# Offsetting three semaphores by one and peeling the first mask load so that no wait has a threshold of zero

A Trainium2 kernel in raw Bass, reviewed for correctness before it was run.

## The reference

~~~python
import numpy as np
import jax
import jax.numpy as jnp
def _softmax(x, axis=-1):
    return jax.nn.softmax(x, axis=axis)
def _gelu(x):
    return jax.nn.gelu(x, approximate=True)
def _silu(x):
    return jax.nn.silu(x)
def _sigmoid(x):
    return jax.nn.sigmoid(x)
def _layernorm(x, axis=-1, eps=1e-05):
    m = jnp.mean(x, axis=axis, keepdims=True)
    v = jnp.var(x, axis=axis, keepdims=True)
    return (x - m) / jnp.sqrt(v + eps)
def _scatter_add(tgt, idx, src, axis=0):
    return tgt.at[idx].add(src)
def _segment_sum(src, seg, n):
    return jax.ops.segment_sum(src, seg, n)
kernel_name = 'mk_adj_ffn_d1_adj_r2_58df77'
def setup_inputs(seed: int=0):
    np.random.seed(seed)
    _w = jnp.asarray
    def _rec_inputs():
        import jax
        import jax.numpy as jnp
        _gk = jax.random.key(seed)
        x = -0.001003 + 1 * jax.random.normal(jax.random.fold_in(_gk, 1), (3327, 256), jnp.float32)
        _a = jax.random.bernoulli(jax.random.fold_in(_gk, 2), 0.00961827, (3327, 3327))
        _a = jnp.logical_or(_a, jnp.eye(3327, dtype=bool))
        _af = _a.astype(jnp.float32)
        adj = _af
        return (x, adj)
    x, adj = _rec_inputs()
    def _L0_gnn_setup():
        import jax, jax.numpy as jnp
        import numpy as np
        N, F, H = (1536, 256, 4)
        D = F // H
        ALPHA = 0.5
        EPS = 1e-06
        def _batchnorm(x, gamma, beta):
            m = jnp.mean(x, axis=0)
            v = jnp.var(x, axis=0)
            return (x - m) * jax.lax.rsqrt(v + EPS) * gamma + beta
        def _masked_softmax(scores, mask):
            s = jnp.where(mask, scores, -jnp.inf)
            att = jax.nn.softmax(s, axis=-1)
            return jnp.where(mask, att, 0.0)
        def _mlp_block(x, Wm, bm, g, b):
            h = jax.nn.elu(x @ Wm.T + bm) + x
            return _batchnorm(h, g, b)
        key = jax.random.key(seed)
        ks = jax.random.split(key, 12)
        X = jax.random.normal(ks[0], (N, F), dtype=jnp.float32)
        eye = jnp.eye(N, dtype=jnp.float32)
        local = (jax.random.uniform(ks[1], (N, N)) < 32.0 / N).astype(jnp.float32)
        local = jnp.clip(local + eye, 0.0, 1.0)
        longr = (jax.random.uniform(ks[2], (N, N)) < 16.0 / N).astype(jnp.float32)
        longr = jnp.clip(longr + eye, 0.0, 1.0)
        W = jax.random.normal(ks[3], (H, D, D), dtype=jnp.float32) * 0.1
        V = jax.random.normal(ks[4], (H, 2, D, 1), dtype=jnp.float32) * 0.1
        return {'X': X, 'local_pattern': local, 'long_range_pattern': longr, 'W': W, 'V': V, 'enc_bn_gamma': jnp.ones((F,), jnp.float32), 'enc_bn_beta': jnp.zeros((F,), jnp.float32), 'enc_mlp_W': jax.random.normal(ks[5], (F, F), dtype=jnp.float32) * 0.02, 'enc_mlp_b': jnp.zeros((F,), jnp.float32), 'enc_mlp_bn_gamma': jnp.ones((F,), jnp.float32), 'enc_mlp_bn_beta': jnp.zeros((F,), jnp.float32), 'dec_mlp_W': jax.random.normal(ks[6], (F, F), dtype=jnp.float32) * 0.02, 'dec_mlp_b': jnp.zeros((F,), jnp.float32), 'dec_mlp_bn_gamma': jnp.ones((F,), jnp.float32), 'dec_mlp_bn_beta': jnp.zeros((F,), jnp.float32)}
    _L0_gnn_all = _L0_gnn_setup()
    _L0_gnn_in = {k: v for k, v in _L0_gnn_all.items() if k in ('W', 'V', 'enc_bn_gamma', 'enc_bn_beta', 'enc_mlp_W', 'enc_mlp_b', 'enc_mlp_bn_gamma', 'enc_mlp_bn_beta', 'dec_mlp_W', 'dec_mlp_b', 'dec_mlp_bn_gamma', 'dec_mlp_bn_beta')}
    del _L0_gnn_all
    def _L0_ffn_setup():
        import jax, jax.numpy as jnp
        import numpy as np
        D_MODEL = 256
        N_EXPERTS = 8
        D_FF = 1024
        TOP_K = 2
        B, S = (2, 1024)
        key = jax.random.key(seed)
        ks = jax.random.split(key, 4)
        init = lambda k, shape, fan_in: jax.random.normal(k, shape, jnp.float32) / np.float32(np.sqrt(fan_in))
        return {'x': jax.random.normal(ks[0], (B, S, D_MODEL), jnp.float32), 'Wg': init(ks[1], (D_MODEL, N_EXPERTS), D_MODEL), 'bg': jnp.zeros((N_EXPERTS,), jnp.float32), 'W1': init(ks[2], (N_EXPERTS, D_MODEL, D_FF), D_MODEL), 'b1': jnp.zeros((N_EXPERTS, D_FF), jnp.float32), 'W2': init(ks[3], (N_EXPERTS, D_FF, D_MODEL), D_FF), 'b2': jnp.zeros((N_EXPERTS, D_MODEL), jnp.float32)}
    _L0_ffn_all = _L0_ffn_setup()
    _L0_ffn_in = {k: v for k, v in _L0_ffn_all.items() if k in ('Wg', 'bg', 'W1', 'b1', 'W2', 'b2')}
    del _L0_ffn_all
    return {'x': x, 'adj': adj, 'L0_gnn_W': _L0_gnn_in['W'], 'L0_gnn_V': _L0_gnn_in['V'], 'L0_gnn_enc_bn_gamma': _L0_gnn_in['enc_bn_gamma'], 'L0_gnn_enc_bn_beta': _L0_gnn_in['enc_bn_beta'], 'L0_gnn_enc_mlp_W': _L0_gnn_in['enc_mlp_W'], 'L0_gnn_enc_mlp_b': _L0_gnn_in['enc_mlp_b'], 'L0_gnn_enc_mlp_bn_gamma': _L0_gnn_in['enc_mlp_bn_gamma'], 'L0_gnn_enc_mlp_bn_beta': _L0_gnn_in['enc_mlp_bn_beta'], 'L0_gnn_dec_mlp_W': _L0_gnn_in['dec_mlp_W'], 'L0_gnn_dec_mlp_b': _L0_gnn_in['dec_mlp_b'], 'L0_gnn_dec_mlp_bn_gamma': _L0_gnn_in['dec_mlp_bn_gamma'], 'L0_gnn_dec_mlp_bn_beta': _L0_gnn_in['dec_mlp_bn_beta'], 'L0_ffn_Wg': _L0_ffn_in['Wg'], 'L0_ffn_bg': _L0_ffn_in['bg'], 'L0_ffn_W1': _L0_ffn_in['W1'], 'L0_ffn_b1': _L0_ffn_in['b1'], 'L0_ffn_W2': _L0_ffn_in['W2'], 'L0_ffn_b2': _L0_ffn_in['b2']}
def reference(x, adj, L0_gnn_W, L0_gnn_V, L0_gnn_enc_bn_gamma, L0_gnn_enc_bn_beta, L0_gnn_enc_mlp_W, L0_gnn_enc_mlp_b, L0_gnn_enc_mlp_bn_gamma, L0_gnn_enc_mlp_bn_beta, L0_gnn_dec_mlp_W, L0_gnn_dec_mlp_b, L0_gnn_dec_mlp_bn_gamma, L0_gnn_dec_mlp_bn_beta, L0_ffn_Wg, L0_ffn_bg, L0_ffn_W1, L0_ffn_b1, L0_ffn_W2, L0_ffn_b2):
    import jax
    import jax.numpy as jnp
    def _L0_gnn_ref(X, local_pattern, long_range_pattern, W, V, enc_bn_gamma, enc_bn_beta, enc_mlp_W, enc_mlp_b, enc_mlp_bn_gamma, enc_mlp_bn_beta, dec_mlp_W, dec_mlp_b, dec_mlp_bn_gamma, dec_mlp_bn_beta):
        import jax, jax.numpy as jnp
        import numpy as np
        N, F, H = (1536, 256, 4)
        D = F // H
        ALPHA = 0.5
        EPS = 1e-06
        def _batchnorm(x, gamma, beta):
            m = jnp.mean(x, axis=0)
            v = jnp.var(x, axis=0)
            return (x - m) * jax.lax.rsqrt(v + EPS) * gamma + beta
        def _masked_softmax(scores, mask):
            s = jnp.where(mask, scores, -jnp.inf)
            att = jax.nn.softmax(s, axis=-1)
            return jnp.where(mask, att, 0.0)
        def _mlp_block(x, Wm, bm, g, b):
            h = jax.nn.elu(x @ Wm.T + bm) + x
            return _batchnorm(h, g, b)
        n = X.shape[0]
        Xh = X.reshape(n, H, D).transpose(1, 0, 2)
        Xw = jnp.einsum('hnd,hde->hne', Xh, W)
        f1 = jnp.einsum('hnd,hd->hn', Xw, V[:, 0, :, 0])
        f2 = jnp.einsum('hnd,hd->hn', Xw, V[:, 1, :, 0])
        sig = jax.nn.sigmoid(f1[:, :, None] + f2[:, None, :])
        lmask = (local_pattern != 0)[None]
        gmask = (long_range_pattern != 0)[None]
        local_att = _masked_softmax(local_pattern[None] * sig, lmask)
        long_att = _masked_softmax(long_range_pattern[None] * sig, gmask)
        att = ALPHA * long_att + (1.0 - ALPHA) * local_att
        Xa = jnp.einsum('hij,hjd->hid', att, Xw)
        Xc = Xa.transpose(1, 0, 2).reshape(n, F)
        Xn = _batchnorm(Xc, enc_bn_gamma, enc_bn_beta)
        emb = _mlp_block(Xn, enc_mlp_W, enc_mlp_b, enc_mlp_bn_gamma, enc_mlp_bn_beta)
        Yh = emb.reshape(n, H, D).transpose(1, 0, 2)
        Y = jnp.einsum('hij,hjd->hid', att, Yh)
        Y = jnp.einsum('hnd,hed->hne', Y, W)
        Yc = Y.transpose(1, 0, 2).reshape(n, F)
        Yc = jax.nn.elu(Yc)
        out = _mlp_block(Yc, dec_mlp_W, dec_mlp_b, dec_mlp_bn_gamma, dec_mlp_bn_beta)
        return out
    def _L0_ffn_ref(x, Wg, bg, W1, b1, W2, b2):
        import jax, jax.numpy as jnp
        import numpy as np
        D_MODEL = 256
        N_EXPERTS = 8
        D_FF = 1024
        TOP_K = 2
        B, S = (2, 1024)
        b, s, d = x.shape
        xt = x.reshape(-1, d)
        logits = xt @ Wg + bg
        probs = jax.nn.softmax(logits, axis=-1)
        top_p, top_i = jax.lax.top_k(probs, TOP_K)
        top_p = top_p / top_p.sum(axis=-1, keepdims=True)
        T = xt.shape[0]
        combine = jnp.zeros((T, N_EXPERTS), x.dtype).at[jnp.arange(T)[:, None], top_i].add(top_p)
        h = jax.nn.relu(jnp.einsum('td,edf->etf', xt, W1) + b1[:, None, :])
        y = jnp.einsum('etf,efd->etd', h, W2) + b2[:, None, :]
        out = jnp.einsum('te,etd->td', combine, y)
        return out.reshape(b, s, d)
    x = x + _L0_gnn_ref(_layernorm(x, axis=-1), adj, adj, L0_gnn_W, L0_gnn_V, L0_gnn_enc_bn_gamma, L0_gnn_enc_bn_beta, L0_gnn_enc_mlp_W, L0_gnn_enc_mlp_b, L0_gnn_enc_mlp_bn_gamma, L0_gnn_enc_mlp_bn_beta, L0_gnn_dec_mlp_W, L0_gnn_dec_mlp_b, L0_gnn_dec_mlp_bn_gamma, L0_gnn_dec_mlp_bn_beta)
    x = x + _L0_ffn_ref(_layernorm(x, axis=-1)[None], L0_ffn_Wg, L0_ffn_bg, L0_ffn_W1, L0_ffn_b1, L0_ffn_W2, L0_ffn_b2)[0]
    return x
_drawn_inputs = setup_inputs
def setup_inputs(seed=0):
    import zlib
    import numpy as np
    out = dict(_drawn_inputs(seed))
    spreads = {'L0_gnn_enc_bn_gamma': (1.0, 0.2),
     'L0_gnn_enc_bn_beta': (0.0, 1.396),
     'L0_gnn_enc_mlp_b': (0.0, 0.34),
     'L0_gnn_enc_mlp_bn_gamma': (1.0, 0.2),
     'L0_gnn_enc_mlp_bn_beta': (0.0, 0.1),
     'L0_gnn_dec_mlp_b': (0.0, 0.1),
     'L0_gnn_dec_mlp_bn_gamma': (1.0, 0.2),
     'L0_gnn_dec_mlp_bn_beta': (0.0, 0.1),
     'L0_ffn_bg': (0.0, 0.1),
     'L0_ffn_b1': (0.0, 0.1),
     'L0_ffn_b2': (0.0, 0.1)}
    factors = {}
    for name, (base, spread) in spreads.items():
        noise = np.random.default_rng([zlib.crc32(name.encode()), seed]).standard_normal(out[name].shape)
        drawn = base * np.exp(spread * noise) if base else spread * noise
        out[name] = jnp.asarray(drawn.astype(out[name].dtype))
    for name, factor in factors.items():
        out[name] = (out[name] * factor).astype(out[name].dtype)
    return out
~~~

## The kernel before

This version passed the check below.

~~~python
from contextlib import ExitStack
import concourse.bass as bass
from concourse import mybir
F32 = mybir.dt.float32
U8 = mybir.dt.uint8
U32 = mybir.dt.uint32
ALU = mybir.AluOpType
ACT = mybir.ActivationFunctionType
P = 128
N = 3327
T = -(-N // P)
NP = T * P
F = 256
KT = F // P
H = 4
D = F // H
HALF = NP // 2
NB = 4
BLK = HALF // NB
BLOCKS = 2 * NB
PASSES = 4
E = 8
FF = 1024
FT = FF // P
TB = 2
FB = T // TB
LN_EPS = 1e-5
BN_EPS = 1e-6
TINY = 1e-30
AHEAD = 2
def build(nc, x, adj_t, w, wt, v, enc_g, enc_b, emw_t, emb, em_g, em_b, dmw_t, dmb, dm_g, dm_b,
          wg, bg, w1, b1, w2, b2, out):
    xw_dram = nc.dram_tensor("xw_scratch", [NP, F], F32, kind="Internal").ap()
    f1_dram = nc.dram_tensor("f1_scratch", [H, NP], F32, kind="Internal").ap()
    inv_dram = nc.dram_tensor("inv_scratch", [2 * PASSES, 2, HALF], F32, kind="Internal").ap()
    with ExitStack() as ctx:
        def sb(name, shape, dt=F32, scope=ctx):
            return scope.enter_context(nc.sbuf_tensor(name, shape, dt))
        def sem(name):
            return ctx.enter_context(nc.semaphore(name))
        ident = sb("ident", [P, P])
        w_bd = sb("w_bd", [P, KT, P])
        wt_bd = sb("wt_bd", [P, KT, P])
        v_bd = sb("v_bd", [P, KT, 2 * H])
        wv = sb("wv", [P, KT, 2 * H])
        emw_sb = sb("emw_sb", [P, KT, F])
        dmw_sb = sb("dmw_sb", [P, KT, F])
        vecs = sb("vecs", [P, 8, KT])
        ENC_G, ENC_B, EMB, EM_G, EM_B, DMB, DM_G, DM_B = range(8)
        bg_sb = sb("bg_sb", [P, E])
        wg_sb = sb("wg_sb", [P, KT, E])
        b1_sb = sb("b1_sb", [P, E, FT])
        b2_sb = sb("b2_sb", [E, F])
        f2h = sb("f2h", [P, T * H])
        stats = sb("stats", [P, T, 6])
        mv = sb("mv", [P, T, 2])
        rstd = sb("rstd", [P, T])
        bnst = sb("bnst", [P, KT, BLOCKS, 6])
        bnmv = sb("bnmv", [P, KT, 2])
        bnsc = sb("bnsc", [P, KT, 4])
        den = sb("den", [P, 2 * HALF // P])
        eiota = sb("eiota", [P, E], U32)
        eidx = sb("eidx", [P, E])
        comb_t = sb("comb_t", [E, P * 2])
        buf_s = sb("buf_s", [P, 2, NP])
        buf_p = sb("buf_p", [P, 2, NP])
        buf_e = sb("buf_e", [P, 2, NP])
        xc = sb("xc", [P, KT, NP])
        stage = sb("stage", [P, 2, 3 * D])
        with ExitStack() as attn:
            mask = sb("mask", [P, T, HALF], U8, attn)
            f1b = sb("f1b", [P, 2, 2, HALF], F32, attn)
            raw = sb("raw", [P, 2, HALF], F32, attn)
            invb = sb("invb", [P, HALF], F32, attn)
        x1 = sb("x1", [P, T, F])
        w1_sb = sb("w1_sb", [P, 2, KT, FF])
        w2_sb = sb("w2_sb", [P, 2, FT, F])
        h_sb = sb("h_sb", [P, FT, TB * P])
        logits = sb("logits", [P, T, E])
        top = sb("top", [P, T, 8])
        topi = sb("topi", [P, T, 8], U32)
        topf = sb("topf", [P, T, 2])
        gate = sb("gate", [P, T, 4])
        hot = sb("hot", [P, 2, T, E])
        comb = sb("comb", [P, T, E])
        ps = ctx.enter_context(nc.psum_tensor("ps", [P, 8, 512], F32))
        x_loaded = [sem(f"x_loaded{i}") for i in range(2)]
        consts_loaded = sem("consts_loaded")
        zeroed = sem("zeroed")
        ident_made = sem("ident_made")
        wv_made = sem("wv_made")
        wv_copied = sem("wv_copied")
        dve_step = sem("dve_step")
        var_ready = sem("var_ready")
        std_ready = sem("std_ready")
        ln_done = sem("ln_done")
        tr_done = sem("tr_done")
        tr_copied = sem("tr_copied")
        xw_done = sem("xw_done")
        xw_copied = sem("xw_copied")
        f1_done = sem("f1_done")
        f1_copied = sem("f1_copied")
        f1_stored = sem("f1_stored")
        xw_stored = sem("xw_stored")
        f1b_loaded = [sem(f"f1b_loaded{i}") for i in range(2)]
        stage_loaded = [sem(f"stage_loaded{i}") for i in range(2)]
        mask_loaded = [sem(f"mask_loaded{i}") for i in range(2)]
        tanh_done = sem("tanh_done")
        exp_done = sem("exp_done")
        masked = sem("masked")
        multiplied = sem("multiplied")
        e_free = sem("e_free")
        bank_done = sem("bank_done")
        raw_copied = sem("raw_copied")
        den_moved = sem("den_moved")
        inv_ready = sem("inv_ready")
        inv_stored = sem("inv_stored")
        inv_spread = sem("inv_spread")
        xc_ready = sem("xc_ready")
        bn_applied = sem("bn_applied")
        z_done = sem("z_done")
        elu_exp = sem("elu_exp")
        elu_relu = sem("elu_relu")
        h_done = sem("h_done")
        emb_done = sem("emb_done")
        et_done = sem("et_done")
        et_copied = sem("et_copied")
        emb_stored = sem("emb_stored")
        res_loaded = sem("res_loaded")
        ot_done = sem("ot_done")
        x1_done = sem("x1_done")
        ln2_done = sem("ln2_done")
        tr2_done = sem("tr2_done")
        tr2_copied = sem("tr2_copied")
        lg_done = sem("lg_done")
        gate_exp = sem("gate_exp")
        gate_in = sem("gate_in")
        comb_done = sem("comb_done")
        ct_done = sem("ct_done")
        ct_copied = sem("ct_copied")
        b2_done = sem("b2_done")
        b2_added = sem("b2_added")
        w_loaded = [sem(f"w_loaded{i}") for i in range(2)]
        up_done = sem("up_done")
        relu_done = sem("relu_done")
        down_done = sem("down_done")
        y_added = sem("y_added")
        out_stored = sem("out_stored")
        NCONST = 0
        xtm = buf_s[:, :, :].rearrange("p a n -> p (a n)").rearrange("p (t f) -> p t f", f=F)
        ptm = buf_p[:, :, :].rearrange("p a n -> p (a n)").rearrange("p (t f) -> p t f", f=F)
        f1row = raw[0:H, :, :].rearrange("p a n -> p (a n)")
        x_tm = x.rearrange("(t p) f -> p t f", p=P)
        T0 = T // 2
        consts = []
        for h in range(H):
            q = slice((h % 2) * D, (h % 2) * D + D)
            consts.append((w_bd[q, h // 2, q], w[h]))
            consts.append((wt_bd[q, h // 2, q], wt[h]))
            for k in range(2):
                consts.append((v_bd[q, h // 2, H * k + h:H * k + h + 1], v[h, k]))
        for n, a in enumerate((enc_g, enc_b, emb, em_g, em_b, dmb, dm_g, dm_b)):
            consts.append((vecs[:, n, :], a.rearrange("(t p) -> p t", p=P)))
        consts += [(emw_sb[:, :, :], emw_t.rearrange("(t p) o -> p t o", p=P)),
                   (dmw_sb[:, :, :], dmw_t.rearrange("(t p) o -> p t o", p=P)),
                   (wg_sb[:, :, :], wg.rearrange("(t p) e -> p t e", p=P)),
                   (b1_sb[:, :, :], b1.rearrange("e (t p) -> p e t", p=P)),
                   (b2_sb[:, :], b2),
                   (bg_sb[:, :], bg.rearrange("(a e) -> a e", a=1).to_broadcast([P, E]))]
        ALL_CONSTS = 16 * len(consts)
        STEPS = T * PASSES
        UNITS = KT * BLOCKS
        block = ctx.enter_context(nc.Block())
        @block.sync
        def _(sp):
            for i in range(2):
                sp.dma_start(xtm[:, i * T0:(i + 1) * T0, :], x_tm[:, i * T0:(i + 1) * T0, :]).then_inc(x_loaded[i], 16)
            sp.wait_ge(zeroed, 3)
            with nc.allow_non_contiguous_dma(reason="small vectors"):
                for dst, src in consts:
                    sp.dma_start(dst, src).then_inc(consts_loaded, 16)
            sp.wait_ge(xw_copied, T)
            sp.dma_start(xw_dram.rearrange("(t p) f -> p t f", p=P), ptm).then_inc(xw_stored, 16)
            sp.wait_ge(f1_copied, BLOCKS)
            sp.dma_start(f1_dram, f1row).then_inc(f1_stored, 16)
            def load_f1(gp):
                half, pair = gp % PASSES // 2, gp % 2
                if gp >= 2:
                    sp.wait_ge(tanh_done, 2 * T * (gp - 1))
                src = f1_dram[2 * pair:2 * pair + 2, half * HALF:(half + 1) * HALF]
                sp.dma_start(f1b[:, gp % 2, :, :], src.rearrange("(a h) n -> a h n", a=1).to_broadcast([P, 2, HALF])) \
                    .then_inc(f1b_loaded[gp % 2], 16)
            sp.wait_ge(f1_stored, 16)
            load_f1(0)
            sp.wait_ge(xw_stored, 16)
            for gp in range(2 * PASSES):
                pair = gp % 2
                if gp + 1 < 2 * PASSES:
                    load_f1(gp + 1)
                if gp == PASSES:
                    sp.wait_ge(emb_stored, 16)
                with sp.Fori(0, T // 2) as t:
                    for s in range(2):
                        sp.wait_ge(e_free, gp * T + t * 2 + s + 1)
                        sp.dma_start(
                            stage[:, s, :].rearrange("p (c d) -> p c d", d=D)[:, 0:3:2, :],
                            xw_dram[bass.ds(t * (2 * P) + s * P, P), pair * P:(pair + 1) * P]
                            .rearrange("p (c d) -> p c d", d=D)).then_inc(stage_loaded[s], 16)
                if gp == PASSES - 1:
                    sp.wait_ge(et_copied, T // 2)
                    sp.dma_start(xw_dram.rearrange("(t p) f -> p t f", p=P), xtm).then_inc(emb_stored, 16)
            sp.wait_ge(masked, 2 * STEPS + AHEAD)
            sp.wait_ge(xc_ready, 4 * PASSES)
            sp.dma_start(x1[:, :, :], x_tm).then_inc(res_loaded, 16)
            def load_expert(e, s):
                sp.dma_start(w1_sb[:, s, :, :], w1[bass.ds(e, 1)].rearrange("a (t p) f -> p (a t) f", p=P)).then_inc(w_loaded[s], 16)
                sp.dma_start(w2_sb[:, s, :, :], w2[bass.ds(e, 1)].rearrange("a (t p) f -> p (a t) f", p=P)).then_inc(w_loaded[s], 16)
            load_expert(0, 0)
            load_expert(1, 1)
            with sp.Fori(1, E // 2) as e2:
                for s in range(2):
                    sp.wait_ge(down_done, e2 * (2 * FB) + (s - 1) * FB)
                    load_expert(e2 * 2 + s, s)
            sp.wait_ge(y_added, E * FB)
            sp.dma_start(out[0:(T - 1) * P, :].rearrange("(t p) f -> p t f", p=P), x1[:, 0:T - 1, :]).then_inc(out_stored, 16)
            sp.dma_start(out[(T - 1) * P:N, :], x1[0:N - (T - 1) * P, T - 1, :]).then_inc(out_stored, 16)
            sp.wait_ge(out_stored, 32)
        @block.gpsimd
        def _(pool):
            nc.gpsimd.memset(w_bd[:, :, :], 0.0).then_inc(zeroed, 1)
            nc.gpsimd.memset(wt_bd[:, :, :], 0.0).then_inc(zeroed, 1)
            nc.gpsimd.memset(v_bd[:, :, :], 0.0).then_inc(zeroed, 1)
            nc.gpsimd.memset(ident[:, :], 0.0).then_inc(zeroed, 1)
            nc.gpsimd.memset(stage[:, :, :], 1.0).then_inc(zeroed, 1)
            nc.gpsimd.iota(eiota[:, :], [[1, E]], base=0, channel_multiplier=0).then_inc(zeroed, 1)
            pool.wait_ge(zeroed, 6)
            nc.gpsimd.tensor_copy(eidx[:, :], eiota[:, :]).then_inc(ident_made, 1)
            nc.gpsimd.affine_select(out=ident[:, :], in_=ident[:, :], compare_op=ALU.not_equal, fill=1.0,
                                    base=0, pattern=[[-1, P]], channel_multiplier=1).then_inc(ident_made, 1)
            def load_masks(count, half, after):
                with pool.Fori(0, T // 2) as t:
                    for s in range(2):
                        if after is not None:
                            pool.wait_ge(masked, t * 2 + (after + s + 1 + AHEAD))
                        pool.wait_ge(mask_loaded[s], (t + count * (T // 2)) * 16)
                        pool.dma_start(mask[:, bass.ds(t * 2 + s, 1), :].rearrange("p a n -> p (a n)"),
                                       adj_t[bass.ds(t * (2 * P) + s * P, P), half * HALF:(half + 1) * HALF]) \
                            .then_inc(mask_loaded[s], 16)
            def spread_inverse(gp):
                pool.wait_ge(raw_copied, 2 * NB * (gp + 1))
                for h in range(2):
                    row = D * (1 - h)
                    pool.dma_start(den[:, h * (HALF // P):(h + 1) * (HALF // P)],
                                   raw[row:row + 1, h, :]).then_inc(den_moved, 16)
                pool.wait_ge(inv_ready, gp + 1)
                for h in range(2):
                    pool.dma_start(inv_dram[gp, h].rearrange("(p c) -> p c", p=P),
                                   den[:, h * (HALF // P):(h + 1) * (HALF // P)]).then_inc(inv_stored, 16)
                pool.wait_ge(inv_stored, 32 * (gp + 1))
                for h in range(2):
                    pool.dma_start(invb[h * D:(h + 1) * D, :],
                                   inv_dram[gp, h:h + 1].to_broadcast([D, HALF])).then_inc(inv_spread, 16)
            load_masks(0, 0, None)
            for gp in range(2 * PASSES):
                if gp:
                    spread_inverse(gp - 1)
                if gp % 2 and gp + 1 < 2 * PASSES:
                    load_masks((gp + 1) // 2, (gp // 2 + 1) % 2, gp * T)
            spread_inverse(2 * PASSES - 1)
        @block.scalar
        def _(act):
            act.wait_ge(var_ready, 1)
            nc.scalar.activation(rstd[:, :], rstd[:, :], ACT.Sqrt).then_inc(std_ready, 1)
            def copy_transposed(t, done, copied, dst):
                act.wait_ge(done, t + 1)
                nc.scalar.activation(dst[:, :, t * P:(t + 1) * P],
                                     ps[:, t % 4, 0:F].rearrange("p (k n) -> p k n", k=KT), ACT.Copy).then_inc(copied, 1)
            for t in range(T):
                copy_transposed(t, tr_done, tr_copied, buf_e)
            for b in range(BLOCKS):
                act.wait_ge(f1_done, b + 1)
                nc.scalar.activation(f1row[:, b * BLK:(b + 1) * BLK], ps[0:H, b % 4, 0:BLK], ACT.Copy).then_inc(f1_copied, 1)
            def tanh(gp, jt, s):
                act.wait_ge(exp_done, (jt + (gp * T - 1)) if gp or not isinstance(jt, int) or jt else 0)
                for h in range(2):
                    col = jt * H + (gp % 2) * 2 + h
                    nc.scalar.activation(buf_s[:, s, h * HALF:(h + 1) * HALF], f1b[:, gp % 2, h, :], ACT.Tanh,
                                         bias=f2h[:, bass.ds(col, 1)], scale=0.5).then_inc(tanh_done, 1)
            def exp(step, s):
                act.wait_ge(tanh_done, step * 2 + 2)
                act.wait_ge(masked, step + 1)
                nc.scalar.activation(buf_p[:, s, :], buf_s[:, s, :], ACT.Exp, scale=0.5).then_inc(exp_done, 1)
            def attention(a):
                for q in range(PASSES):
                    gp = a * PASSES + q
                    g0 = gp * T
                    act.wait_ge(f1b_loaded[gp % 2], 16 * (gp // 2 + 1))
                    tanh(gp, 0, 0)
                    with act.Fori(0, T // 2 - 1) as t:
                        tanh(gp, t * 2 + 1, 1)
                        exp(t * 2 + g0, 0)
                        tanh(gp, t * 2 + 2, 0)
                        exp(t * 2 + (g0 + 1), 1)
                    tanh(gp, T - 1, 1)
                    exp(g0 + T - 2, 0)
                    exp(g0 + T - 1, 1)
            def bn_sqrt(n):
                act.wait_ge(var_ready, n + 1)
                nc.scalar.activation(bnsc[:, :, 0], bnsc[:, :, 0], ACT.Sqrt).then_inc(std_ready, 1)
            def elu_parts(base, bias):
                for u in range(UNITS):
                    m, b = u // BLOCKS, u % BLOCKS
                    cols = slice(b * BLK, (b + 1) * BLK)
                    act.wait_ge(z_done, base + u + 1)
                    z = ps[:, u % 8, 0:BLK]
                    bb = 0.0 if bias is None else vecs[:, bias, m:m + 1]
                    nc.scalar.activation(buf_s[:, m, cols], z, ACT.Exp, bias=bb).then_inc(elu_exp, 1)
                    nc.scalar.activation(buf_p[:, m, cols], z, ACT.Relu, bias=bb).then_inc(elu_relu, 1)
            act.wait_ge(xw_copied, T)
            act.wait_ge(xw_stored, 16)
            attention(0)
            bn_sqrt(1)
            elu_parts(0, EMB)
            bn_sqrt(2)
            for t in range(T // 2):
                act.wait_ge(et_done, t + 1)
                nc.scalar.activation(xtm[:, 2 * t:2 * t + 2, :], ps[:, t % 8, :].rearrange("p (t f) -> p t f", f=F),
                                     ACT.Copy).then_inc(et_copied, 1)
            act.wait_ge(emb_stored, 16)
            attention(1)
            elu_parts(UNITS, None)
            elu_parts(2 * UNITS, DMB)
            bn_sqrt(3)
            act.wait_ge(var_ready, 5)
            nc.scalar.activation(rstd[:, :], rstd[:, :], ACT.Sqrt).then_inc(std_ready, 1)
            for t in range(T):
                copy_transposed(t, tr2_done, tr2_copied, buf_e)
            act.wait_ge(gate_in, 1)
            nc.scalar.activation(gate[:, :, 1], gate[:, :, 0], ACT.Exp).then_inc(gate_exp, 1)
            with act.Fori(0, E) as e:
                with act.Fori(0, FB) as n:
                    for f in range(FT):
                        act.wait_ge(up_done, e * (FB * FT) + n * FT + (f // 2 * 2 + 2))
                        if f == 0:
                            act.wait_ge(down_done, e * FB + n)
                        nc.scalar.activation(h_sb[:, f, :], ps[:, f // 2, (f % 2) * 256:(f % 2) * 256 + 256], ACT.Relu,
                                             bias=b1_sb[:, bass.ds(e, 1), f:f + 1].rearrange("p a b -> p (a b)")).then_inc(relu_done, 1)
        @block.vector
        def _(dve):
            steps = [0]
            def link(ins):
                steps[0] += 1
                ins.then_inc(dve_step, 1)
                dve.wait_ge(dve_step, steps[0])
            dve.sem_inc(masked, AHEAD)
            dve.wait_ge(consts_loaded, ALL_CONSTS)
            dve.wait_ge(ident_made, 2)
            def layer_norm(src, dst, n, done, loaded):
                for t in range(T):
                    if loaded is not None and t % T0 == 0:
                        dve.wait_ge(loaded[t // T0], 16)
                    last = nc.vector.bn_stats(stats[:, t, :], src[:, t, :])
                link(last)
                for t in range(T):
                    last = nc.vector.bn_aggr(mv[:, t, :], stats[:, t, :])
                link(last)
                nc.vector.tensor_scalar(rstd[:, :], mv[:, :, 1], LN_EPS, None, ALU.add).then_inc(var_ready, 1)
                dve.wait_ge(std_ready, n)
                link(nc.vector.reciprocal(rstd[:, :], rstd[:, :]))
                for t in range(T):
                    nc.vector.tensor_scalar(dst[:, t, :], src[:, t, :], mv[:, t, 0:1], rstd[:, t:t + 1],
                                            ALU.subtract, ALU.mult).then_inc(done, 1)
            layer_norm(xtm, xtm, 1, ln_done, x_loaded)
            dve.wait_ge(wv_made, 1)
            nc.vector.tensor_copy(wv[:, :, :], ps[:, 7, 0:KT * 2 * H].rearrange("p (k c) -> p k c", k=KT)).then_inc(wv_copied, 1)
            for t in range(T):
                dve.wait_ge(xw_done, t + 1)
                nc.vector.tensor_copy(ptm[:, t, :], ps[:, 4 + t % 3, 0:F])
                nc.vector.tensor_scalar(f2h[:, t * H:(t + 1) * H], ps[:, 4 + t % 3, F:F + H], 0.5, None, ALU.mult).then_inc(xw_copied, 1)
            def mask_steps(gp, t0, t1):
                with dve.Fori(t0, t1) as t:
                    for s in range(2):
                        dve.wait_ge(exp_done, gp * T + t * 2 + s + 1)
                        if gp % 2 == 0:
                            dve.wait_ge(mask_loaded[s], (t + (gp // 2 * (T // 2) + 1)) * 16)
                        dve.wait_ge(e_free, gp * T + t * 2 + s + 1)
                        nc.vector.tensor_tensor(
                            buf_e[:, s, :].rearrange("p (h n) -> p h n", h=2),
                            buf_p[:, s, :].rearrange("p (h n) -> p h n", h=2),
                            mask[:, bass.ds(t * 2 + s, 1), :].to_broadcast([P, 2, HALF]),
                            ALU.mult).then_inc(masked, 1)
            def invert(gp):
                dve.wait_ge(den_moved, 32 * (gp + 1))
                link(nc.vector.tensor_scalar(den[:, :], den[:, :], TINY, None, ALU.max))
                nc.vector.reciprocal(den[:, :], den[:, :]).then_inc(inv_ready, 1)
            def normalise(gp):
                dve.wait_ge(inv_spread, 32 * (gp + 1))
                half, pair = gp % PASSES // 2, gp % 2
                for h in range(2):
                    q = slice(h * D, (h + 1) * D)
                    nc.vector.tensor_tensor(xc[q, pair, half * HALF:(half + 1) * HALF], raw[q, h, :], invb[q, :],
                                            ALU.mult).then_inc(xc_ready, 1)
            def attention(a):
                for q in range(PASSES):
                    gp = a * PASSES + q
                    if q:
                        mask_steps(gp, 0, 3)
                        invert(gp - 1)
                        mask_steps(gp, 3, 6)
                        normalise(gp - 1)
                        dve.wait_ge(xc_ready, 2 * gp)
                        mask_steps(gp, 6, T // 2)
                    else:
                        mask_steps(gp, 0, T // 2)
                    for b in range(2 * NB):
                        dve.wait_ge(bank_done, 2 * NB * gp + b + 1)
                        nc.vector.tensor_copy(raw[:, b // NB, b % NB * BLK:(b % NB + 1) * BLK], ps[:, b, 0:BLK]).then_inc(raw_copied, 1)
                invert(a * PASSES + PASSES - 1)
                normalise(a * PASSES + PASSES - 1)
            def batch_norm(n, src, g, b):
                for k in range(KT):
                    for c in range(BLOCKS):
                        hi = min((c + 1) * BLK, N)
                        last = nc.vector.bn_stats(bnst[:, k, c, :], src[:, k, c * BLK:hi])
                link(last)
                for k in range(KT):
                    last = nc.vector.bn_aggr(bnmv[:, k, :], bnst[:, k, :, :].rearrange("p a b -> p (a b)"))
                link(last)
                nc.vector.tensor_scalar(bnsc[:, :, 0], bnmv[:, :, 1], BN_EPS, None, ALU.add).then_inc(var_ready, 1)
                dve.wait_ge(std_ready, n)
                link(nc.vector.reciprocal(bnsc[:, :, 1], bnsc[:, :, 0]))
                link(nc.vector.tensor_tensor(bnsc[:, :, 2], bnsc[:, :, 1], vecs[:, g, :], ALU.mult))
                link(nc.vector.tensor_tensor(bnsc[:, :, 1], bnsc[:, :, 2], bnmv[:, :, 0], ALU.mult))
                link(nc.vector.tensor_tensor(bnsc[:, :, 3], vecs[:, b, :], bnsc[:, :, 1], ALU.subtract))
                for k in range(KT):
                    for c in range(2):
                        nc.vector.tensor_scalar(src[:, k, c * HALF:(c + 1) * HALF], src[:, k, c * HALF:(c + 1) * HALF],
                                                bnsc[:, k, 2:3], bnsc[:, k, 3:4], ALU.mult, ALU.add).then_inc(bn_applied, 1)
            def elu(base, dst, res):
                for u in range(UNITS):
                    m, b = u // BLOCKS, u % BLOCKS
                    cols = slice(b * BLK, (b + 1) * BLK)
                    dve.wait_ge(elu_relu, base + u + 1)
                    link(nc.vector.scalar_tensor_tensor(buf_p[:, m, cols], buf_s[:, m, cols], 1.0, buf_p[:, m, cols], ALU.min, ALU.add))
                    if res is None:
                        nc.vector.tensor_scalar(dst[:, m, cols], buf_p[:, m, cols], -1.0, None, ALU.add).then_inc(h_done, 1)
                    else:
                        nc.vector.scalar_tensor_tensor(dst[:, m, cols], buf_p[:, m, cols], -1.0, res[:, m, cols], ALU.add, ALU.add).then_inc(h_done, 1)
            attention(0)
            dve.wait_ge(xc_ready, 2 * PASSES)
            batch_norm(2, xc, ENC_G, ENC_B)
            elu(0, buf_e, xc)
            dve.wait_ge(h_done, UNITS)
            batch_norm(3, buf_e, EM_G, EM_B)
            attention(1)
            elu(UNITS, buf_e, None)
            elu(2 * UNITS, xc, buf_e)
            dve.wait_ge(h_done, 3 * UNITS)
            batch_norm(4, xc, DM_G, DM_B)
            dve.wait_ge(res_loaded, 16)
            for t in range(T):
                dve.wait_ge(ot_done, t + 1)
                last = nc.vector.tensor_tensor(x1[:, t, :], x1[:, t, :], ps[:, t % 8, 0:F], ALU.add).then_inc(x1_done, 1)
            dve.wait_ge(x1_done, T)
            layer_norm(x1, ptm, 5, ln2_done, None)
            dve.wait_ge(lg_done, 1)
            link(nc.vector.tensor_tensor(logits[:, :, :], ps[:, 7, 0:T * E].rearrange("p (t e) -> p t e", e=E),
                                         bg_sb[:, :].rearrange("p (a e) -> p a e", a=1).to_broadcast([P, T, E]), ALU.add))
            for t in range(T):
                last = nc.vector.max(top[:, t, :], logits[:, t, :])
            link(last)
            for t in range(T):
                last = nc.vector.max_index(topi[:, t, :], top[:, t, :], logits[:, t, :])
            link(last)
            nc.vector.tensor_copy(topf[:, :, :], topi[:, :, 0:2])
            nc.vector.tensor_tensor(gate[:, :, 0], top[:, :, 1], top[:, :, 0], ALU.subtract).then_inc(gate_in, 1)
            dve.wait_ge(gate_exp, 1)
            link(nc.vector.tensor_scalar(gate[:, :, 2], gate[:, :, 1], 1.0, None, ALU.add))
            link(nc.vector.reciprocal(gate[:, :, 2], gate[:, :, 2]))
            link(nc.vector.tensor_tensor(gate[:, :, 3], gate[:, :, 2], gate[:, :, 1], ALU.mult))
            for k in range(2):
                link(nc.vector.tensor_tensor(hot[:, k, :, :], eidx[:, :].rearrange("p (a e) -> p a e", a=1).to_broadcast([P, T, E]),
                                             topf[:, :, k:k + 1].to_broadcast([P, T, E]), ALU.is_equal))
                link(nc.vector.tensor_tensor(hot[:, k, :, :], hot[:, k, :, :], gate[:, :, 2 + k:3 + k].to_broadcast([P, T, E]), ALU.mult))
            link(nc.vector.tensor_tensor(comb[:, :, :], hot[:, 0, :, :], hot[:, 1, :, :], ALU.add))
            dve.sem_inc(comb_done, 1)
            for t in range(T):
                dve.wait_ge(ct_done, t + 1)
                nc.vector.tensor_copy(comb_t[:, (t % 2) * P:(t % 2 + 1) * P], ps[0:E, 4 + t % 2, 0:P]).then_inc(ct_copied, 1)
                dve.wait_ge(b2_done, t + 1)
                nc.vector.tensor_tensor(x1[:, t, :], x1[:, t, :], ps[:, 6, 0:F], ALU.add).then_inc(b2_added, 1)
            dve.wait_ge(b2_added, T)
            with dve.Fori(0, E) as e:
                with dve.Fori(0, FB) as n:
                    dve.wait_ge(down_done, e * FB + n + 1)
                    for i in range(TB):
                        row = x1[:, bass.ds(n * TB + i, 1), :].rearrange("p a f -> p (a f)")
                        last = nc.vector.scalar_tensor_tensor(
                            row, ps[:, 4 + i, 0:F],
                            comb[:, bass.ds(n * TB + i, 1), bass.ds(e, 1)].rearrange("p a f -> p (a f)"), row, ALU.mult, ALU.add)
                    last.then_inc(y_added, 1)
        @block.tensor
        def _(pe):
            pe.sem_inc(e_free, AHEAD)
            pe.wait_ge(ident_made, 2)
            pe.wait_ge(consts_loaded, ALL_CONSTS)
            for k in range(KT):
                last = nc.tensor.matmul(ps[:, 7, k * 2 * H:(k + 1) * 2 * H], wt_bd[:, k, :], v_bd[:, k, :], start=True, stop=True)
            last.then_inc(wv_made, 1)
            def transposes(src, ready, done, copied):
                for t in range(T):
                    pe.wait_ge(ready, t + 1)
                    if t >= 4:
                        pe.wait_ge(copied, t - 3)
                    for k in range(KT):
                        last = nc.tensor.transpose(ps[:, t % 4, k * P:(k + 1) * P], src[:, t, k * P:(k + 1) * P], ident[:, :])
                    last.then_inc(done, 1)
            transposes(xtm, ln_done, tr_done, tr_copied)
            pe.wait_ge(wv_copied, 1)
            for t in range(T):
                pe.wait_ge(tr_copied, t + 1)
                if t >= 3:
                    pe.wait_ge(xw_copied, t - 2)
                for k in range(KT):
                    nc.tensor.matmul(ps[:, 4 + t % 3, k * P:(k + 1) * P], buf_e[:, k, t * P:(t + 1) * P], w_bd[:, k, :], start=True, stop=True)
                for k in range(KT):
                    last = nc.tensor.matmul(ps[:, 4 + t % 3, F:F + H], buf_e[:, k, t * P:(t + 1) * P], wv[:, k, H:2 * H],
                                            start=(k == 0), stop=(k == KT - 1))
                last.then_inc(xw_done, 1)
            for b in range(BLOCKS):
                if b >= 4:
                    pe.wait_ge(f1_copied, b - 3)
                for k in range(KT):
                    last = nc.tensor.matmul(ps[0:H, b % 4, 0:BLK], wv[:, k, 0:H], buf_e[:, k, b * BLK:(b + 1) * BLK],
                                            start=(k == 0), stop=(k == KT - 1))
                last.then_inc(f1_done, 1)
            def product(gp, t, s, first, last_step):
                pe.wait_ge(masked, t * 2 + (gp * T + s + 1 + AHEAD))
                pe.wait_ge(stage_loaded[s], (t + (gp * (T // 2) + 1)) * 16)
                for h in range(2):
                    for b in range(NB):
                        if first and gp:
                            pe.wait_ge(raw_copied, 2 * NB * (gp - 1) + h * NB + b + 1)
                        mm = nc.tensor.matmul(ps[:, h * NB + b, 0:BLK], stage[:, s, h * D:h * D + P],
                                              buf_e[:, s, h * HALF + b * BLK:h * HALF + (b + 1) * BLK],
                                              start=first, stop=last_step)
                        if last_step:
                            mm.then_inc(bank_done, 1)
                if last_step:
                    pe.wait_ge(bank_done, 2 * NB * (gp + 1))
                    pe.sem_inc(e_free, 1)
                else:
                    mm.then_inc(e_free, 1)
            def attention(a):
                for q in range(PASSES):
                    gp = a * PASSES + q
                    product(gp, 0, 0, True, False)
                    product(gp, 0, 1, False, False)
                    with pe.Fori(1, T // 2 - 1) as t:
                        product(gp, t, 0, False, False)
                        product(gp, t, 1, False, False)
                    product(gp, T // 2 - 1, 0, False, False)
                    product(gp, T // 2 - 1, 1, False, True)
            def layer(base, wsb, src, ready, count):
                for u in range(UNITS):
                    m, b = u // BLOCKS, u % BLOCKS
                    if u == 0:
                        pe.wait_ge(ready, count)
                    if u >= 8:
                        pe.wait_ge(elu_relu, base + u - 7)
                    if wsb is wt_bd:
                        mm = nc.tensor.matmul(ps[:, u % 8, 0:BLK], wt_bd_use[:, m, :], src[:, m, b * BLK:(b + 1) * BLK], start=True, stop=True)
                    else:
                        for k in range(KT):
                            mm = nc.tensor.matmul(ps[:, u % 8, 0:BLK], wsb[:, k, m * P:(m + 1) * P], src[:, k, b * BLK:(b + 1) * BLK],
                                                  start=(k == 0), stop=(k == KT - 1))
                    mm.then_inc(z_done, 1)
            wt_bd_use = wt_bd
            attention(0)
            pe.wait_ge(raw_copied, 2 * NB * PASSES)
            layer(0, emw_sb, xc, bn_applied, 4)
            pe.wait_ge(bn_applied, 8)
            for t in range(T // 2):
                if t < 8:
                    pe.wait_ge(elu_relu, UNITS)
                else:
                    pe.wait_ge(et_copied, t - 7)
                for i in range(2):
                    for k in range(KT):
                        last = nc.tensor.transpose(ps[:, t % 8, i * F + k * P:i * F + (k + 1) * P],
                                                   buf_e[:, k, (2 * t + i) * P:(2 * t + i + 1) * P], ident[:, :])
                last.then_inc(et_done, 1)
            pe.wait_ge(et_copied, T // 2)
            attention(1)
            pe.wait_ge(raw_copied, 4 * NB * PASSES)
            layer(UNITS, wt_bd, xc, xc_ready, 4 * PASSES)
            pe.wait_ge(elu_relu, 2 * UNITS)
            layer(2 * UNITS, dmw_sb, buf_e, h_done, 2 * UNITS)
            pe.wait_ge(elu_relu, 3 * UNITS)
            pe.wait_ge(bn_applied, 12)
            for t in range(T):
                if t >= 8:
                    pe.wait_ge(x1_done, t - 7)
                for k in range(KT):
                    last = nc.tensor.transpose(ps[:, t % 8, k * P:(k + 1) * P], xc[:, k, t * P:(t + 1) * P], ident[:, :])
                last.then_inc(ot_done, 1)
            pe.wait_ge(x1_done, T)
            transposes(ptm, ln2_done, tr2_done, tr2_copied)
            pe.wait_ge(tr2_copied, T)
            for t in range(T):
                for k in range(KT):
                    last = nc.tensor.matmul(ps[:, 7, t * E:(t + 1) * E], buf_e[:, k, t * P:(t + 1) * P], wg_sb[:, k, :],
                                            start=(k == 0), stop=(k == KT - 1))
            last.then_inc(lg_done, 1)
            pe.wait_ge(comb_done, 1)
            for t in range(T):
                if t >= 2:
                    pe.wait_ge(ct_copied, t - 1)
                nc.tensor.transpose(ps[0:E, 4 + t % 2, 0:P], comb[:, t, :], ident[:, :]).then_inc(ct_done, 1)
                pe.wait_ge(ct_copied, t + 1)
                if t:
                    pe.wait_ge(b2_added, t)
                nc.tensor.matmul(ps[:, 6, 0:F], comb_t[:, (t % 2) * P:(t % 2 + 1) * P], b2_sb[:, :], start=True, stop=True).then_inc(b2_done, 1)
            pe.wait_ge(b2_added, T)
            with pe.Fori(0, E // 2) as e2:
                for s in range(2):
                    with pe.Fori(0, FB) as n:
                        pe.wait_ge(w_loaded[s], (e2 + 1) * 32)
                        for f in range(FT):
                            for k in range(KT):
                                mm = nc.tensor.matmul(ps[:, f // 2, (f % 2) * 256:(f % 2) * 256 + 256], w1_sb[:, s, k, f * P:(f + 1) * P],
                                                      buf_e[:, k, bass.ds(n * (TB * P), TB * P)], start=(k == 0), stop=(k == KT - 1))
                            mm.then_inc(up_done, 1)
                        pe.wait_ge(relu_done, e2 * (2 * FB * FT) + n * FT + (s * FB * FT + FT))
                        pe.wait_ge(y_added, e2 * (2 * FB) + n + s * FB)
                        for i in range(TB):
                            for f in range(FT):
                                mm = nc.tensor.matmul(ps[:, 4 + i, 0:F], h_sb[:, f, i * P:(i + 1) * P], w2_sb[:, s, f, :],
                                                      start=(f == 0), stop=(f == FT - 1))
                        mm.then_inc(down_done, 1)
_OUT = ("out_dram", (N, F))
def kernel(x, adj, L0_gnn_W, L0_gnn_V, L0_gnn_enc_bn_gamma, L0_gnn_enc_bn_beta, L0_gnn_enc_mlp_W, L0_gnn_enc_mlp_b,
           L0_gnn_enc_mlp_bn_gamma, L0_gnn_enc_mlp_bn_beta, L0_gnn_dec_mlp_W, L0_gnn_dec_mlp_b,
           L0_gnn_dec_mlp_bn_gamma, L0_gnn_dec_mlp_bn_beta, L0_ffn_Wg, L0_ffn_bg, L0_ffn_W1, L0_ffn_b1,
           L0_ffn_W2, L0_ffn_b2):
    import numpy as np
    import concourse.bacc as bacc
    from concourse.bass_utils import run_bass_kernel_spmd
    xp = np.zeros((NP, F), np.float32)
    xp[:N] = np.asarray(x)
    adj_t = np.zeros((NP, NP), np.float32)
    adj_t[:N, :N] = np.asarray(adj).T
    w = np.asarray(L0_gnn_W)
    host = {
        "x": xp, "adj_t": adj_t, "w": w, "wt": w.transpose(0, 2, 1), "v": L0_gnn_V,
        "enc_g": L0_gnn_enc_bn_gamma, "enc_b": L0_gnn_enc_bn_beta,
        "emw_t": np.asarray(L0_gnn_enc_mlp_W).T, "emb": L0_gnn_enc_mlp_b,
        "em_g": L0_gnn_enc_mlp_bn_gamma, "em_b": L0_gnn_enc_mlp_bn_beta,
        "dmw_t": np.asarray(L0_gnn_dec_mlp_W).T, "dmb": L0_gnn_dec_mlp_b,
        "dm_g": L0_gnn_dec_mlp_bn_gamma, "dm_b": L0_gnn_dec_mlp_bn_beta,
        "wg": L0_ffn_Wg, "bg": L0_ffn_bg, "w1": L0_ffn_W1, "b1": L0_ffn_b1, "w2": L0_ffn_W2, "b2": L0_ffn_b2,
    }
    nc = bacc.Bacc("TRN2", target_bir_lowering=False, num_devices=1)
    arrays, args = {}, {}
    for name, a in host.items():
        a = np.ascontiguousarray(np.asarray(a))
        arrays[f"in_{name}"] = a
        args[name] = nc.dram_tensor(f"in_{name}", a.shape, mybir.dt.from_np(a.dtype), kind="ExternalInput").ap()
    out = nc.dram_tensor(_OUT[0], _OUT[1], F32, kind="ExternalOutput").ap()
    build(nc, out=out, **args)
    r = run_bass_kernel_spmd(nc, [arrays], core_ids=[0])
    return r.results[0][_OUT[0]]
~~~

## The change

The change removes waits whose threshold is zero on a first loop trip. `exp_done`, `down_done` and `y_added` each receive one increment at the start of the engine that later counts them up, and every wait on them is meant to be raised by one. The mask loader issues its first pair of DMAs outside the loop, because that pair has no earlier load to wait for. The data flow, the buffers and the arithmetic stay as they were.

~~~diff
--- before.py
+++ after.py
@@ -218,11 +218,11 @@
             load_expert(0, 0)
             load_expert(1, 1)
             with sp.Fori(1, E // 2) as e2:
                 for s in range(2):
-                    sp.wait_ge(down_done, e2 * (2 * FB) + (s - 1) * FB)
+                    sp.wait_ge(down_done, e2 * (2 * FB) + ((s - 1) * FB + 1))
                     load_expert(e2 * 2 + s, s)
-            sp.wait_ge(y_added, E * FB)
+            sp.wait_ge(y_added, E * FB + 1)
             sp.dma_start(out[0:(T - 1) * P, :].rearrange("(t p) f -> p t f", p=P), x1[:, 0:T - 1, :]).then_inc(out_stored, 16)
             sp.dma_start(out[(T - 1) * P:N, :], x1[0:N - (T - 1) * P, T - 1, :]).then_inc(out_stored, 16)
             sp.wait_ge(out_stored, 32)
         @block.gpsimd
@@ -237,16 +237,20 @@
             nc.gpsimd.tensor_copy(eidx[:, :], eiota[:, :]).then_inc(ident_made, 1)
             nc.gpsimd.affine_select(out=ident[:, :], in_=ident[:, :], compare_op=ALU.not_equal, fill=1.0,
                                     base=0, pattern=[[-1, P]], channel_multiplier=1).then_inc(ident_made, 1)
             def load_masks(count, half, after):
-                with pool.Fori(0, T // 2) as t:
+                def load_pair(t):
                     for s in range(2):
                         if after is not None:
                             pool.wait_ge(masked, t * 2 + (after + s + 1 + AHEAD))
-                        pool.wait_ge(mask_loaded[s], (t + count * (T // 2)) * 16)
+                        if count or not isinstance(t, int):
+                            pool.wait_ge(mask_loaded[s], (t + count * (T // 2)) * 16)
                         pool.dma_start(mask[:, bass.ds(t * 2 + s, 1), :].rearrange("p a n -> p (a n)"),
                                        adj_t[bass.ds(t * (2 * P) + s * P, P), half * HALF:(half + 1) * HALF]) \
                             .then_inc(mask_loaded[s], 16)
+                load_pair(0)
+                with pool.Fori(1, T // 2) as t:
+                    load_pair(t)
             def spread_inverse(gp):
                 pool.wait_ge(raw_copied, 2 * NB * (gp + 1))
                 for h in range(2):
                     row = D * (1 - h)
@@ -268,8 +272,9 @@
                     load_masks((gp + 1) // 2, (gp // 2 + 1) % 2, gp * T)
             spread_inverse(2 * PASSES - 1)
         @block.scalar
         def _(act):
+            act.sem_inc(exp_done, 1)
             act.wait_ge(var_ready, 1)
             nc.scalar.activation(rstd[:, :], rstd[:, :], ACT.Sqrt).then_inc(std_ready, 1)
             def copy_transposed(t, done, copied, dst):
                 act.wait_ge(done, t + 1)
@@ -280,9 +285,9 @@
             for b in range(BLOCKS):
                 act.wait_ge(f1_done, b + 1)
                 nc.scalar.activation(f1row[:, b * BLK:(b + 1) * BLK], ps[0:H, b % 4, 0:BLK], ACT.Copy).then_inc(f1_copied, 1)
             def tanh(gp, jt, s):
-                act.wait_ge(exp_done, (jt + (gp * T - 1)) if gp or not isinstance(jt, int) or jt else 0)
+                act.wait_ge(exp_done, jt + gp * T if gp or not isinstance(jt, int) else 1)
                 for h in range(2):
                     col = jt * H + (gp % 2) * 2 + h
                     nc.scalar.activation(buf_s[:, s, h * HALF:(h + 1) * HALF], f1b[:, gp % 2, h, :], ACT.Tanh,
                                          bias=f2h[:, bass.ds(col, 1)], scale=0.5).then_inc(tanh_done, 1)
@@ -341,9 +346,9 @@
                 with act.Fori(0, FB) as n:
                     for f in range(FT):
                         act.wait_ge(up_done, e * (FB * FT) + n * FT + (f // 2 * 2 + 2))
                         if f == 0:
-                            act.wait_ge(down_done, e * FB + n)
+                            act.wait_ge(down_done, e * FB + n + 1)
                         nc.scalar.activation(h_sb[:, f, :], ps[:, f // 2, (f % 2) * 256:(f % 2) * 256 + 256], ACT.Relu,
                                              bias=b1_sb[:, bass.ds(e, 1), f:f + 1].rearrange("p a b -> p (a b)")).then_inc(relu_done, 1)
         @block.vector
         def _(dve):
@@ -352,8 +357,9 @@
                 steps[0] += 1
                 ins.then_inc(dve_step, 1)
                 dve.wait_ge(dve_step, steps[0])
             dve.sem_inc(masked, AHEAD)
+            dve.sem_inc(y_added, 1)
             dve.wait_ge(consts_loaded, ALL_CONSTS)
             dve.wait_ge(ident_made, 2)
             def layer_norm(src, dst, n, done, loaded):
                 for t in range(T):
@@ -379,9 +385,9 @@
                 nc.vector.tensor_scalar(f2h[:, t * H:(t + 1) * H], ps[:, 4 + t % 3, F:F + H], 0.5, None, ALU.mult).then_inc(xw_copied, 1)
             def mask_steps(gp, t0, t1):
                 with dve.Fori(t0, t1) as t:
                     for s in range(2):
-                        dve.wait_ge(exp_done, gp * T + t * 2 + s + 1)
+                        dve.wait_ge(exp_done, t * 2 + (gp * T + s + 2))
                         if gp % 2 == 0:
                             dve.wait_ge(mask_loaded[s], (t + (gp // 2 * (T // 2) + 1)) * 16)
                         dve.wait_ge(e_free, gp * T + t * 2 + s + 1)
                         nc.vector.tensor_tensor(
@@ -491,9 +497,9 @@
                 nc.vector.tensor_tensor(x1[:, t, :], x1[:, t, :], ps[:, 6, 0:F], ALU.add).then_inc(b2_added, 1)
             dve.wait_ge(b2_added, T)
             with dve.Fori(0, E) as e:
                 with dve.Fori(0, FB) as n:
-                    dve.wait_ge(down_done, e * FB + n + 1)
+                    dve.wait_ge(down_done, e * FB + n + 2)
                     for i in range(TB):
                         row = x1[:, bass.ds(n * TB + i, 1), :].rearrange("p a f -> p (a f)")
                         last = nc.vector.scalar_tensor_tensor(
                             row, ps[:, 4 + i, 0:F],
@@ -501,8 +507,9 @@
                     last.then_inc(y_added, 1)
         @block.tensor
         def _(pe):
             pe.sem_inc(e_free, AHEAD)
+            pe.sem_inc(down_done, 1)
             pe.wait_ge(ident_made, 2)
             pe.wait_ge(consts_loaded, ALL_CONSTS)
             for k in range(KT):
                 last = nc.tensor.matmul(ps[:, 7, k * 2 * H:(k + 1) * 2 * H], wt_bd[:, k, :], v_bd[:, k, :], start=True, stop=True)
@@ -631,9 +638,9 @@
                                 mm = nc.tensor.matmul(ps[:, f // 2, (f % 2) * 256:(f % 2) * 256 + 256], w1_sb[:, s, k, f * P:(f + 1) * P],
                                                       buf_e[:, k, bass.ds(n * (TB * P), TB * P)], start=(k == 0), stop=(k == KT - 1))
                             mm.then_inc(up_done, 1)
                         pe.wait_ge(relu_done, e2 * (2 * FB * FT) + n * FT + (s * FB * FT + FT))
-                        pe.wait_ge(y_added, e2 * (2 * FB) + n + s * FB)
+                        pe.wait_ge(y_added, e2 * (2 * FB) + n + (s * FB + 1))
                         for i in range(TB):
                             for f in range(FT):
                                 mm = nc.tensor.matmul(ps[:, 4 + i, 0:F], h_sb[:, f, i * P:(i + 1) * P], w2_sb[:, s, f, :],
                                                       start=(f == 0), stop=(f == FT - 1))
~~~

## The check

The check is the build for the chip, then a run in the instruction-level simulator with its race detector on. The run must end, and the outputs must be finite and agree with the reference within bounds. The ways it can end:

A. it passes
B. a data race: two accesses to the same memory (SBUF, PSUM or DRAM) that nothing orders, a PSUM bank conflict among them
C. a semaphore race: a wait that different increments can meet, or an increment or clear that is not ordered with a wait and can change what the wait sees
D. deadlock or hang: instructions wait on each other for ever, whether the build finds the cycle, the simulator stops, or the run times out
E. NaN or inf turns up in an output or on the way
F. wrong values: finite, but they differ from the reference by more than the check allows
G. a read of memory that was never written or still holds another tile's data, or an access out of bounds
H. the build refuses the kernel: no space, an operand or instruction that the hardware rules do not allow, or a check of the builder such as low-precision accumulation
I. the chip stops the program with an error

## The review, before the run

Constants: T = 26, T//2 = 13, FB = 13, FT = 8, E = 8, PASSES = 4, AHEAD = 2.

**`down_done`.** PE seeds it with 1 and adds one per (expert, n).
- ACT waits `e * FB + n + 1`, so all earlier down products have finished reading `h_sb`. Safe.
- DVE waits `e * FB + n + 2`, so the current product is in PSUM. Safe.
- SP at e2=1, s=0 waits 26 - 12 = 14, the seed plus expert 0. At s=1 it waits 27. Both weight slots are free by then. Safe.

**`y_added`.** DVE seeds it with 1.
- PE waits `e2 * (2 * FB) + n + (s * FB + 1)`, so every earlier read of banks 4 and 5 is done.
- SP waits `E * FB + 1` = 105, the seed plus 104 additions. Safe.

**Seeds.** Each seed is issued by the engine that makes the later increments and long before them. `masked` and `e_free` already used this form in the version that passed. No wait can be met by an unintended competing increment.

**`load_masks`.** With count=0 the first pair skips the wait, and trips 1 to 12 wait `t*16` as before. With count 1 to 3, `load_pair(0)` keeps both the `masked` wait and the `mask_loaded` wait. Integer arguments to `bass.ds` already occur in `load_expert(0, 0)`. Safe.

**`exp_done` in `mask_steps`.** The threshold `t * 2 + (gp * T + s + 2)` is the seed plus exps 0 through the current step. Safe.

**`exp_done` in `tanh`.** This is the place that deserves the least trust. `tanh(jt)` overwrites `buf_s[:, s, :]`, which `exp(jt-2)` reads. The wait must therefore cover jt + gp*T - 1 exps plus the seed, which is jt + gp*T.
- For gp ≥ 1 the new threshold is exactly that.
- For gp = 0 inside the `Fori`, jt is symbolic and the threshold is jt, which is right. The first trip, jt=1, needs only the seed.
- For gp = 0, jt = 0 the threshold 1 is right.
- For gp = 0 there is one more Python integer: the epilogue call `tanh(gp, T - 1, 1)` with jt = 25. The old condition ended in `or jt` and gave 24. The new one, `jt + gp * T if gp or not isinstance(jt, int) else 1`, gives 1 where 25 is needed.

The last loop trip (t = 11) on ACT issues tanh 23 into slot 1, exp 22 from slot 0, tanh 24 into slot 0 and exp 23 from slot 1. The epilogue then issues tanh 25 into slot 1. Its wait was met by the seed at kernel start, so it can start while exp 23 is still reading `buf_s[:, 1, :]`.

No other wait closes this. Exp 23 waits for `tanh_done` and `masked` before it starts, which orders the two tanh writes (23 and 25) but not exp 23's own read against tanh 25. The completion of exp 23 is visible only through `exp_done`.

Both instructions run on ACT, so the question is whether queue order counts as an order for a write after a read. The kernel never relies on it elsewhere. Dependent DVE operations go through `link`, the `raw` reuse has `dve.wait_ge(xc_ready, 2 * gp)`, and every other tanh drains the exp directly in front of it. Without a semaphore wait or an explicit drain, a pipelined engine has nothing to prove that exp 23 has finished. If the detector accepts queue order for this hazard, the values would come out right and the version passes.

**Deadlock.** No wait is raised beyond what will be counted, and the faulty one is too weak. **Numerics, shapes, dtypes, space:** unchanged. **Uninitialised reads:** none added, since the peeled load writes slots 0 and 1 before the `mask_loaded` waits of `mask_steps`.

Chances: A 0.27, B 0.66, C 0.02, D 0.01, E 0.005, F 0.02, G 0.005, H 0.01, I 0.

Forecast: B.

## The result

The version failed with a data race.

~~~text
RaceCondition: Single-core race (core 0)
WRITE(buf_s) without proper synchronization with prior op READ(buf_s) which is Activation instruction #109, but this WRITE is only synchronized with Activation instructions through #106.
Prior Instruction I-816 : ACT Activation wait:S[masked]>=R[Activation_tmp_793] out=[dt.float32@buf_p_set+3328:[[6656, 128], [1, 3328]]] in=[dt.float32@buf_s_set+3328:[[6656, 128], [1, 3328]], 0, 0.5, 0] func=ActivationFunctionType.Exp  update:S[exp_done]++1
Current Instruction I-820 : ACT Activation wait:S[exp_done]>=1 out=[dt.float32@buf_s_set+3328:[[6656, 128], [1, 1664]]] in=[dt.float32@f1b_set:[[6656, 128], [1, 1664]], dt.float32@f2h_set+100:[[104, 128], [1, 1]], 0.5, 0] func=ActivationFunctionType.Tanh  update:S[tanh_done]++1
~~~

## The repair

A later version passed the same check. Against the failing version:

~~~diff
--- before.py
+++ after.py
@@ -286,7 +286,7 @@
                 act.wait_ge(f1_done, b + 1)
                 nc.scalar.activation(f1row[:, b * BLK:(b + 1) * BLK], ps[0:H, b % 4, 0:BLK], ACT.Copy).then_inc(f1_copied, 1)
             def tanh(gp, jt, s):
-                act.wait_ge(exp_done, jt + gp * T if gp or not isinstance(jt, int) else 1)
+                act.wait_ge(exp_done, jt + gp * T if gp or not isinstance(jt, int) else max(jt, 1))
                 for h in range(2):
                     col = jt * H + (gp % 2) * 2 + h
                     nc.scalar.activation(buf_s[:, s, h * HALF:(h + 1) * HALF], f1b[:, gp % 2, h, :], ACT.Tanh,
~~~

## Why

The cause is the new wait in `tanh`: `act.wait_ge(exp_done, jt + gp * T if gp or not isinstance(jt, int) else 1)`. With gp = 0, every Python integer `jt` gets threshold 1. Two calls pass an integer: `tanh(gp, 0, 0)`, for which 1 is right, and `tanh(gp, T - 1, 1)` after the loop, with jt = 25.

The needed value follows from slot reuse. `tanh(jt)` writes the slot of `buf_s` that exp jt-2 reads. For jt = 25 that is exp 23, so 24 exps (0 to 23) must be complete. With the seed from `act.sem_inc(exp_done, 1)` the count is 25. The old expression gave 25 + 0 - 1 = 24 without a seed, which is the same requirement. The rewrite dropped the `or jt` that had sent jt = 25 to the full formula.

The message fits this call and no other:
- The write waits for `exp_done>=1`. Any pass with gp ≥ 1 would wait for at least 26.
- Its bias is `f2h_set+100`. With `col = jt * H + (gp % 2) * 2 + h`, the value 100 is 25*4 + 0 + 0, so jt = 25 and h = 0.
- Its output is `buf_s_set+3328`. NP is 3328, so this is slot 1, and 1664 elements are the first half.

The instruction numbers also count out. Taking ACT's activations in code order from 1:
- One Sqrt, 26 transposed copies and 8 f1 copies make 35. The two activations of tanh 0 make 37.
- Each of the 12 loop trips adds six, which gives 109.
- The last trip (t = 11) holds tanh 23 as #104 and #105, exp 22 as #106, tanh 24 as #107 and #108, and exp 23 as #109.

Tanh 24 waited for 24, which is the seed plus exps 0 to 22. That is the "through #106" of the message. Exp 23 is #109, the unordered read. The next write, tanh 25, asks only for the seed and so adds no knowledge about exp 23.

No other wait fills the gap. Exp 23 itself waits on `tanh_done` and `masked`, but those order it after earlier work. They say nothing of its own completion, which its increment of `exp_done` reports.

The repair replaces `else 1` by `else max(jt, 1)`. For jt = 0 this stays 1. For jt = 25 it becomes 25, the seed plus exps 0 to 23. The wait can be met, because exp 23 stands before tanh 25 in ACT's code and needs nothing from it. This restores the missing order and is a cure, not a way to quiet the check. It is the only line changed, and that version passed.

The rest of the change has no part in the failure: the seeds and raised thresholds of `down_done` and `y_added`, the raised wait in `mask_steps`, and the peeled first pair in `load_masks`. They are unchanged in the passing version. The seed of `exp_done` is sound too; but once it has run, a wait with threshold 1 is already met.

The evidence does not settle whether values would have been wrong, since the run stopped at the race.

## On a chip

Harm looks unlikely for this pair but is not excluded, and no chip run is shown. The Trainium skill's "PSUM — Partial Sum Buffer" calls ScalarE's queue strict FIFO, and its "ScalarE: Activation LUTs" page gives one element per cycle with back-to-back activations overlapping by about 93 ns. By that, exp 23 should be near the end of its 3328 columns, well past the first half, when tanh 25 starts; neither page promises this order for a write after a read.

## The review in hindsight

The review named the faulty call, the hazard and the letter. The deciding step was to evaluate the new conditional separately for each caller with gp = 0, including "one more Python integer: the epilogue call `tanh(gp, T - 1, 1)` with jt = 25", and to set 1 against the needed 25. It then searched for another wait that could cover exp 23 and found none; the tool's message bears this out.

One supporting statement is too broad: "every other tanh drains the exp directly in front of it". For gp ≥ 1, `tanh(gp, 0, 0)` follows `exp(g0 + T - 1, 1)` of the previous pass, and its threshold gp*T covers exps only through gp*T - 2. That is enough, since it writes slot 0 and the exp in front reads slot 1. The sound statement is that every other tanh whose slot an earlier exp has read waits for the last such exp. The forecast did not depend on the difference.

## What to carry to other kernels

When a threshold expression is rewritten, list every call that reaches it and compute old and new values for each, including prologue and epilogue calls that pass Python integers. A test such as `isinstance(jt, int)` separates loop from straight-line calls, not first from last. When a semaphore is seeded, a leftover threshold equal to the seed covers none of the increments that follow the seed. An instruction that overwrites memory which an earlier instruction on the same engine reads can still need a wait that covers the earlier one's completion: the race detector here rejected such a write after a read within ACT.
